# Gated cross-attention over padded memory keys with a final RMS norm

A Trainium2 kernel in raw Bass, and a series of changes to it. Each change is traced through the code, then its result is given.

The kernel handles 32 batches as four groups of eight; three groups run in a `Fori` loop and the last is unrolled. For each batch the tensor engine forms scores from projected queries, transposes the softmax numerators, attends over the memory and transposes the result, while gate and context products for 128-row tiles and query products for column units fill the gaps. Each operand of a `product` call is split into a high part, written by the scalar engine, and a low part, written by the vector or pool engine, and three partial products are summed in PSUM. The vector engine also finds maxima, forms the gated sum and applies the norm; the pool engine computes the inverse root mean square; the sync engine issues all transfers. Counting semaphores order the engines: each producer adds one per piece of work, such as a batch, a tile, a query piece or a weight chunk, or 16 per transfer, and each consumer waits for an absolute count.

## The reference

~~~python
import numpy as np
import jax
import jax.numpy as jnp
def _softmax(x, axis=-1):
    return jax.nn.softmax(x, axis=axis)
def _gelu(x):
    return jax.nn.gelu(x, approximate=True)
def _silu(x):
    return jax.nn.silu(x)
def _sigmoid(x):
    return jax.nn.sigmoid(x)
def _layernorm(x, axis=-1, eps=1e-05):
    m = jnp.mean(x, axis=axis, keepdims=True)
    v = jnp.var(x, axis=axis, keepdims=True)
    return (x - m) / jnp.sqrt(v + eps)
def _scatter_add(tgt, idx, src, axis=0):
    return tgt.at[idx].add(src)
def _segment_sum(src, seg, n):
    return jax.ops.segment_sum(src, seg, n)
kernel_name = 'mk_xattn_seq_d1_seqx_r4_bf79f8'
def setup_inputs(seed: int=0):
    np.random.seed(seed)
    _w = jnp.asarray
    def _rec_inputs():
        import jax
        import jax.numpy as jnp
        _rk = jax.random.key(seed)
        x = -0.000125 + 0.9999 * jax.random.normal(jax.random.fold_in(_rk, 1), (32, 112, 512), jnp.float32)
        _lenS = 112 - jax.random.randint(jax.random.fold_in(_rk, 7), (32,), 0, max(1, 112 // 4) + 1, jnp.int32)
        _lenS2 = 375 - jax.random.randint(jax.random.fold_in(_rk, 8), (32,), 0, max(1, 375 // 4) + 1, jnp.int32)
        _ctx_1024P = jax.random.normal(jax.random.fold_in(_rk, 11), (32, 16, 256), jnp.float32)
        _ctx_1024c = jax.random.dirichlet(jax.random.fold_in(_rk, 511), 0.3 * jnp.ones((16,), jnp.float32), (32, 375))
        _ctx_1024t = jnp.einsum('bsk,bkd->bsd', _ctx_1024c, _ctx_1024P)
        _ctx_1024t = _ctx_1024t * jax.lax.rsqrt(jnp.mean(jnp.square(_ctx_1024t)) + 1e-12) * 0.953939
        ctx_1024 = 4.13588e-05 + 0.999923 * (_ctx_1024t + 0.3 * jax.random.normal(jax.random.fold_in(_rk, 611), (32, 375, 256), jnp.float32))
        return (x, ctx_1024)
    x, ctx_1024 = _rec_inputs()
    def _L0_xattn_setup():
        import jax, jax.numpy as jnp
        import numpy as np
        EPS = 1e-06
        def _rmsnorm(x, w):
            var = jnp.mean(jnp.square(x), axis=-1, keepdims=True)
            return x * jax.lax.rsqrt(var + EPS) * w
        key = jax.random.key(seed)
        ks = jax.random.split(key, 6)
        B, N, M = (4, 1024, 512)
        d_model, memory_dim = (512, 256)
        hidden_states = jax.random.normal(ks[0], (B, N, d_model), dtype=jnp.float32)
        memory = jax.random.normal(ks[1], (B, M, memory_dim), dtype=jnp.float32)
        W_mem = jax.random.normal(ks[2], (d_model, memory_dim), dtype=jnp.float32) / np.sqrt(memory_dim)
        W_gate = jax.random.normal(ks[3], (d_model, 2 * d_model), dtype=jnp.float32) / np.sqrt(2 * d_model)
        b_gate = jax.random.normal(ks[4], (d_model,), dtype=jnp.float32) * 0.01
        norm_w = jnp.ones((d_model,), dtype=jnp.float32)
        return {'hidden_states': hidden_states, 'memory': memory, 'W_mem': W_mem, 'W_gate': W_gate, 'b_gate': b_gate, 'norm_w': norm_w}
    _L0_xattn_all = _L0_xattn_setup()
    _L0_xattn_in = {k: v for k, v in _L0_xattn_all.items() if k in ('W_mem', 'W_gate', 'b_gate', 'norm_w')}
    del _L0_xattn_all
    return {'x': x, 'ctx_1024': ctx_1024, 'L0_xattn_W_mem': _L0_xattn_in['W_mem'], 'L0_xattn_W_gate': _L0_xattn_in['W_gate'], 'L0_xattn_b_gate': _L0_xattn_in['b_gate'], 'L0_xattn_norm_w': _L0_xattn_in['norm_w']}
def reference(x, ctx_1024, L0_xattn_W_mem, L0_xattn_W_gate, L0_xattn_b_gate, L0_xattn_norm_w):
    import jax
    import jax.numpy as jnp
    def _L0_xattn_ref(hidden_states, memory, W_mem, W_gate, b_gate, norm_w):
        import jax, jax.numpy as jnp
        import numpy as np
        EPS = 1e-06
        def _rmsnorm(x, w):
            var = jnp.mean(jnp.square(x), axis=-1, keepdims=True)
            return x * jax.lax.rsqrt(var + EPS) * w
        D = hidden_states.shape[-1]
        memory_proj = jnp.einsum('bme,de->bmd', memory, W_mem)
        scores = jnp.einsum('bnd,bmd->bnm', hidden_states, memory_proj) / jnp.sqrt(jnp.float32(D))
        attn = jax.nn.softmax(scores, axis=-1)
        memory_context = jnp.einsum('bnm,bmd->bnd', attn, memory_proj)
        gate_input = jnp.concatenate([hidden_states, memory_context], axis=-1)
        gate = jax.nn.sigmoid(jnp.einsum('bnf,df->bnd', gate_input, W_gate) + b_gate)
        fused = hidden_states + gate * memory_context
        return _rmsnorm(fused, norm_w)
    x = _L0_xattn_ref(x, ctx_1024, L0_xattn_W_mem, L0_xattn_W_gate, L0_xattn_b_gate, L0_xattn_norm_w)
    return x
_drawn_inputs = setup_inputs
def setup_inputs(seed=0):
    import zlib
    import numpy as np
    out = dict(_drawn_inputs(seed))
    spreads = {'L0_xattn_norm_w': (1.0, 0.2)}
    factors = {'L0_xattn_b_gate': 50.561}
    for name, (base, spread) in spreads.items():
        noise = np.random.default_rng([zlib.crc32(name.encode()), seed]).standard_normal(out[name].shape)
        drawn = base * np.exp(spread * noise) if base else spread * noise
        out[name] = jnp.asarray(drawn.astype(out[name].dtype))
    for name, factor in factors.items():
        out[name] = (out[name] * factor).astype(out[name].dtype)
    return out
~~~

## The kernel

This version passes the check below.

~~~python
from contextlib import ExitStack
import concourse.bass as bass
from concourse import mybir
F32 = mybir.dt.float32
F32R = mybir.dt.float32r
ACT = mybir.ActivationFunctionType
ALU = mybir.AluOpType
AX = mybir.AxisListType
P = 128
BATCHES, ROWS, D = 32, 112, 512
KEYS, E = 375, 256
EPS = 1e-6
GROUP = 8
GROUPS = BATCHES // GROUP
COLS = GROUP * ROWS
TILES = COLS // P
DC, EC = D // P, E // P
KC = -(-KEYS // P)
KPAD = KC * P
KEVEN = KEYS + KEYS % 2
UNITS = [(0, 256), (256, 320), (576, 320)]
PIECES = len(UNITS) * EC
WARM_UP = 12
SPLIT_AT = (4, 6, 7)
X_SLOTS = 4
def unit_of(batch):
    end = (batch + 1) * ROWS
    return next(u for u, (c, n) in enumerate(UNITS) if end <= c + n)
def last_tile_of(unit):
    c, n = UNITS[unit]
    return (c + n - 1) // P
def x_slot_use(g, t):
    slot = t % X_SLOTS
    a_group = len(range(slot, TILES, X_SLOTS))
    return a_group * g + t // X_SLOTS + 1
def y_slot_use(g, t):
    a_group = len(range(t % 2, TILES, 2))
    return a_group * g + t // 2
def build_gated_cross_attention(nc, x_d, xT_d, mem_d, memT_d, wm_d, wmT_d, wgT_d, b_d, nw_d, out_d):
    ctx = ExitStack()
    with ctx:
        def sb(name, shape, dt=F32):
            return ctx.enter_context(nc.sbuf_tensor(name, shape, dt))
        def pb(name, shape):
            return ctx.enter_context(nc.psum_tensor(name, shape, F32))
        def sem(name):
            return ctx.enter_context(nc.semaphore(name))
        ident = sb("ident", [P, P])
        wm_raw = sb("wm_raw", [P, DC, E])
        wm_hi, wm_lo = (sb(f"wm_{s}", [P, DC, E], F32R) for s in ("hi", "lo"))
        wmT_hi, wmT_lo = (sb(f"wmT_{s}", [P, EC, D], F32R) for s in ("hi", "lo"))
        wgx_hi, wgx_lo = (sb(f"wgx_{s}", [P, DC, D], F32R) for s in ("hi", "lo"))
        wga_hi, wga_lo = (sb(f"wga_{s}", [P, EC, D], F32R) for s in ("hi", "lo"))
        wgc_hi, wgc_lo = (sb(f"wgc_{s}", [P, DC, D], F32R) for s in ("hi", "lo"))
        zeros = sb("zeros", [P, D], mybir.dt.bfloat16)
        b_gate = sb("b_gate", [P, D])
        norm_w = sb("norm_w", [P, D])
        xT_raw = sb("xT_raw", [P, DC, COLS])
        xT_hi, xT_lo = (sb(f"xT_{s}", [P, DC, COLS], F32R) for s in ("hi", "lo"))
        qT_hi, qT_lo = (sb(f"qT_{s}", [P, EC, COLS], F32R) for s in ("hi", "lo"))
        amT_hi, amT_lo = (sb(f"amT_{s}", [P, EC, COLS], F32R) for s in ("hi", "lo"))
        memT_raw = sb("memT_raw", [P, 2, EC, KEVEN])
        memT_hi, memT_lo = (sb(f"memT_{s}", [P, 2, EC, KEVEN], F32R) for s in ("hi", "lo"))
        mem_raw = sb("mem_raw", [P, 2, KC, E])
        mem_hi, mem_lo = (sb(f"mem_{s}", [P, 2, KC, E], F32R) for s in ("hi", "lo"))
        probs = sb("probs", [ROWS, 2, KPAD])
        pT_hi, pT_lo = (sb(f"pT_{s}", [P, 2, KC, ROWS], F32R) for s in ("hi", "lo"))
        am = sb("am", [ROWS, E])
        x_rows = sb("x_rows", [P, X_SLOTS, D])
        work = sb("work", [P, 8, D])
        z, h, y = work[:, 0:2], work[:, 2:4], work[:, 4:6]
        u, squares = work[:, 6], work[:, 7]
        top = sb("top", [ROWS, 2])
        shift = sb("shift", [ROWS, 2])
        total = sb("total", [ROWS, 2])
        share = sb("share", [ROWS, 2])
        meansq = sb("meansq", [P, 2])
        guarded = sb("guarded", [P, 2])
        rstd = sb("rstd", [P, 2])
        minus_half = sb("minus_half", [P, 1])
        eps = sb("eps", [P, 1])
        wgc_raw = work[:, 0:DC]
        wmT_raw = work[:, DC:DC + EC]
        wgx_raw = x_rows
        q_ps = [pb(f"q_ps{i}", [P, D]) for i in range(2)]
        score_ps = pb("score_ps", [P, D])
        pT_ps = pb("pT_ps", [P, D])
        am_bank = pb("am_bank", [P, D])
        ctx_ps = pb("ctx_ps", [P, D])
        gate_ps = [pb(f"gate_ps{i}", [P, D]) for i in range(2)]
        wga_ps = [ctx_ps, gate_ps[1]]
        scores = score_ps[0:ROWS, 0:KEVEN]
        probsT = pT_ps[:, 0:KC * ROWS].rearrange("p (c n) -> p c n", c=KC)
        am_ps = am_bank[0:ROWS, 0:E]
        amT_ps = am_bank[:, E:E + EC * ROWS].rearrange("p (c n) -> p c n", c=EC)
        wmT_loaded, vectors_loaded = sem("wmT_loaded"), sem("vectors_loaded")
        wm_loaded = [sem(f"wm_loaded{i}") for i in range(2)]
        wgx_loaded = [sem(f"wgx_loaded{i}") for i in range(2)]
        wgc_loaded = [sem(f"wgc_loaded{i}") for i in range(2)]
        x0_loaded, x0_hi_ready, x0_lo_ready = sem("x0_loaded"), sem("x0_hi_ready"), sem("x0_lo_ready")
        wgc_hi_ready, wgc_lo_ready = sem("wgc_hi_ready"), sem("wgc_lo_ready")
        zeros_ready = sem("zeros_ready")
        wm_hi_ready, wm_lo_ready = sem("wm_hi_ready"), sem("wm_lo_ready")
        wgx_hi_ready, wgx_lo_ready = sem("wgx_hi_ready"), sem("wgx_lo_ready")
        wmT_hi_ready, wmT_lo_ready = sem("wmT_hi_ready"), sem("wmT_lo_ready")
        wga_done, wga_hi_ready, wga_lo_ready = sem("wga_done"), sem("wga_hi_ready"), sem("wga_lo_ready")
        blank_ready, ident_ready, padding_ready = sem("blank_ready"), sem("ident_ready"), sem("padding_ready")
        constants_ready = sem("constants_ready")
        xT_loaded = [sem(f"xT_loaded{i}") for i in range(len(UNITS))]
        memT_loaded = [sem(f"memT_loaded{i}") for i in range(2)]
        mem_loaded = [sem(f"mem_loaded{i}") for i in range(2)]
        x_loaded = [sem(f"x_loaded{i}") for i in range(X_SLOTS)]
        y_stored = [sem(f"y_stored{i}") for i in range(2)]
        xT_hi_ready, xT_lo_ready = sem("xT_hi_ready"), sem("xT_lo_ready")
        memT_hi_ready, memT_lo_ready = sem("memT_hi_ready"), sem("memT_lo_ready")
        mem_hi_ready, mem_lo_ready = sem("mem_hi_ready"), sem("mem_lo_ready")
        q_done, q_hi_ready, q_lo_ready = sem("q_done"), sem("q_hi_ready"), sem("q_lo_ready")
        scores_done, top_ready, shift_ready = sem("scores_done"), sem("top_ready"), sem("shift_ready")
        probs_ready, share_ready = sem("probs_ready"), sem("share_ready")
        pT_done, pT_hi_ready, pT_lo_ready = sem("pT_done"), sem("pT_hi_ready"), sem("pT_lo_ready")
        am_done, am_ready = sem("am_done"), sem("am_ready")
        amT_done, amT_hi_ready, amT_lo_ready = sem("amT_done"), sem("amT_hi_ready"), sem("amT_lo_ready")
        gate_x_done, gate_done, ctx_done = sem("gate_x_done"), sem("gate_done"), sem("ctx_done")
        z_ready, tanh_ready, u_ready, h_ready = sem("z_ready"), sem("tanh_ready"), sem("u_ready"), sem("h_ready")
        meansq_ready, guarded_ready, rstd_ready = sem("meansq_ready"), sem("guarded_ready"), sem("rstd_ready")
        y_ready = sem("y_ready")
        block = ctx.enter_context(nc.Block())
        @block.sync
        def _(sp):
            def load_xT(g, unit):
                c, n = UNITS[unit]
                sp.dma_start(xT_raw[:, :, c:c + n], xT_d[g, :, :, c:c + n]).then_inc(xT_loaded[unit], 16)
            def load_memory(batch, slot):
                sp.dma_start(memT_raw[:, slot], memT_d[batch]).then_inc(memT_loaded[slot], 16)
                sp.dma_start(mem_raw[:, slot], mem_d[batch]).then_inc(mem_loaded[slot], 16)
            def load_x(tile, slot):
                sp.dma_start(x_rows[:, slot], x_d[tile]).then_inc(x_loaded[slot], 16)
            c, n = UNITS[0]
            half = DC // 2
            sp.dma_start(wm_raw[:, 0:half], wm_d[:, 0:half]).then_inc(wm_loaded[0], 16)
            sp.dma_start(xT_raw[:, 0:half, c:c + n], xT_d[0, :, 0:half, c:c + n]).then_inc(x0_loaded, 16)
            sp.dma_start(wm_raw[:, half:DC], wm_d[:, half:DC]).then_inc(wm_loaded[1], 16)
            sp.dma_start(xT_raw[:, half:DC, c:c + n], xT_d[0, :, half:DC, c:c + n]).then_inc(xT_loaded[0], 16)
            for i in range(2):
                sp.dma_start(wgc_raw[:, half * i:half * (i + 1)],
                             wgT_d[:, DC + half * i:DC + half * (i + 1)]).then_inc(wgc_loaded[i], 16)
            load_xT(0, 1)
            sp.dma_start(memT_raw[:, 0], memT_d[0]).then_inc(memT_loaded[0], 16)
            load_xT(0, 2)
            sp.dma_start(wmT_raw, wmT_d).then_inc(wmT_loaded, 16)
            for i in range(2):
                sp.dma_start(wgx_raw[:, half * i:half * (i + 1)],
                             wgT_d[:, half * i:half * (i + 1)]).then_inc(wgx_loaded[i], 16)
            sp.dma_start(mem_raw[:, 0], mem_d[0]).then_inc(mem_loaded[0], 16)
            load_memory(1, 1)
            sp.dma_start(b_gate[:], b_d.partition_broadcast(P)).then_inc(vectors_loaded, 16)
            sp.dma_start(norm_w[:], nw_d.partition_broadcast(P)).then_inc(vectors_loaded, 16)
            for slot in range(2):
                sp.sem_inc(y_stored[slot], 16)
            sp.wait_ge(wgx_lo_ready, 2)
            for t in range(X_SLOTS):
                load_x(t, t)
            def finish(g, t, last):
                sp.wait_ge(h_ready, TILES * g + t + 1)
                if t + X_SLOTS < TILES:
                    load_x(TILES * g + t + X_SLOTS, t % X_SLOTS)
                elif not last:
                    load_x(TILES * (g + 1) + t % X_SLOTS, t % X_SLOTS)
                sp.wait_ge(y_ready, TILES * g + t + 1)
                sp.dma_start(out_d[TILES * g + t], y[:, t % 2]).then_inc(y_stored[t % 2], 16)
            def group(g, last):
                for b in range(GROUP):
                    if not last or b + 2 < GROUP:
                        sp.wait_ge(memT_lo_ready, GROUP * g + b + 1)
                        sp.wait_ge(mem_lo_ready, GROUP * g + b + 1)
                        load_memory(GROUP * g + b + 2, b % 2)
                    if not last and b in (1, 3, 5):
                        unit = b // 2
                        sp.wait_ge(xT_lo_ready, len(UNITS) * g + unit + 1)
                        load_xT(g + 1, unit)
                    if b >= 3:
                        finish(g, b - 3, last)
                finish(g, TILES - 2, last)
                finish(g, TILES - 1, last)
            with sp.Fori(0, GROUPS - 1) as g:
                group(g, False)
            group(GROUPS - 1, True)
            for slot in range(2):
                sp.wait_ge(y_stored[slot], 16 * (1 + y_slot_use(GROUPS, slot)))
        @block.tensor
        def _(pe):
            def product(out, lefts, rights, first=True, last=True):
                n = 3 * len(lefts)
                i = 0
                for (l_hi, l_lo), (r_hi, r_lo) in zip(lefts, rights):
                    for left, right in ((l_hi, r_hi), (l_hi, r_lo), (l_lo, r_hi)):
                        mm = pe.matmul(out, left, right, start=first and i == 0, stop=last and i == n - 1)
                        i += 1
                return mm
            WHOLE, OPEN, CLOSE = (True, True), (True, False), (False, True)
            def chunks_of(part, n):
                first, last = part
                return range(0 if first else n // 2, n if last else n // 2)
            def q_piece(g, unit, half, part=WHOLE):
                n = EC * unit + half
                if half == 0 and part[0]:
                    pe.wait_ge(xT_hi_ready, len(UNITS) * g + unit + 1)
                    pe.wait_ge(xT_lo_ready, len(UNITS) * g + unit + 1)
                if n >= 2 and part[0]:
                    pe.wait_ge(q_lo_ready, PIECES * g + n - 1)
                c, w = UNITS[unit]
                es = slice(half * P, (half + 1) * P)
                mm = product(q_ps[n % 2][:, 0:w],
                             [(wm_hi[:, i, es], wm_lo[:, i, es]) for i in chunks_of(part, DC)],
                             [(xT_hi[:, i, c:c + w], xT_lo[:, i, c:c + w]) for i in chunks_of(part, DC)], *part)
                if part[1]:
                    mm.then_inc(q_done, 1)
            def score(g, b):
                pe.wait_ge(q_lo_ready, PIECES * g + EC * (unit_of(b) + 1))
                pe.wait_ge(memT_hi_ready, GROUP * g + b + 1)
                pe.wait_ge(memT_lo_ready, GROUP * g + b + 1)
                cols = slice(b * ROWS, (b + 1) * ROWS)
                product(scores,
                        [(qT_hi[:, c, cols], qT_lo[:, c, cols]) for c in range(EC)],
                        [(memT_hi[:, b % 2, c], memT_lo[:, b % 2, c]) for c in range(EC)]).then_inc(scores_done, 1)
            def probs_turn(g, b):
                pe.wait_ge(probs_ready, GROUP * g + b + 1)
                for c in range(KC):
                    mm = pe.transpose(probsT[:, c], probs[:, b % 2, c * P:(c + 1) * P], ident[0:ROWS, 0:ROWS])
                mm.then_inc(pT_done, 1)
            def attend(g, b):
                pe.wait_ge(pT_lo_ready, GROUP * g + b + 1)
                pe.wait_ge(mem_hi_ready, GROUP * g + b + 1)
                pe.wait_ge(mem_lo_ready, GROUP * g + b + 1)
                if b > 0:
                    pe.wait_ge(amT_lo_ready, GROUP * g + b)
                product(am_ps,
                        [(pT_hi[:, b % 2, c], pT_lo[:, b % 2, c]) for c in range(KC)],
                        [(mem_hi[:, b % 2, c], mem_lo[:, b % 2, c]) for c in range(KC)]).then_inc(am_done, 1)
            def am_turn(g, b):
                pe.wait_ge(am_ready, GROUP * g + b + 1)
                for c in range(EC):
                    mm = pe.transpose(amT_ps[:, c], am[:, c * P:(c + 1) * P], ident[0:ROWS, 0:ROWS])
                mm.then_inc(amT_done, 1)
            def gate_x(g, t, part=WHOLE):
                pe.wait_ge(wgx_lo_ready, 2 if part[1] else 1)
                if t == 1:
                    pe.wait_ge(wga_lo_ready, EC)
                if t >= 2 and part[0]:
                    pe.wait_ge(z_ready, TILES * g + t - 1)
                cols = slice(t * P, (t + 1) * P)
                mm = product(gate_ps[t % 2][:],
                             [(xT_hi[:, i, cols], xT_lo[:, i, cols]) for i in chunks_of(part, DC)],
                             [(wgx_hi[:, i], wgx_lo[:, i]) for i in chunks_of(part, DC)], part[0], False)
                if part[1]:
                    mm.then_inc(gate_x_done, 1)
            def am_columns(t, part=WHOLE):
                cols = slice(t * P, (t + 1) * P)
                return [(amT_hi[:, c, cols], amT_lo[:, c, cols]) for c in chunks_of(part, EC)]
            def gate_am(g, t):
                pe.wait_ge(amT_lo_ready, GROUP * g + t + 2)
                product(gate_ps[t % 2][:], am_columns(t),
                        [(wga_hi[:, c], wga_lo[:, c]) for c in range(EC)], first=False).then_inc(gate_done, 1)
            def context(g, t, part=WHOLE):
                pe.wait_ge(wmT_hi_ready, 1)
                pe.wait_ge(wmT_lo_ready, 1)
                if t > 0 and part[0]:
                    pe.wait_ge(u_ready, TILES * g + t)
                mm = product(ctx_ps[:], am_columns(t, part),
                             [(wmT_hi[:, c], wmT_lo[:, c]) for c in chunks_of(part, EC)], *part)
                if part[1]:
                    mm.then_inc(ctx_done, 1)
            def fillers(g, b):
                if b == 0:
                    return ([(q_piece, 1, 1)], [(gate_x, 0, OPEN)], [(q_piece, 2, 0, OPEN)])
                if b == 1:
                    return ([(q_piece, 2, 0, CLOSE), (gate_x, 0, CLOSE)], [(gate_x, 1, OPEN)], [(q_piece, 2, 1, OPEN)])
                gates = [(q_piece, 2, 1, CLOSE), (gate_x, 1, CLOSE)] if b == 2 else [(gate_x, b - 1)]
                return (gates, [(gate_am, b - 2)], [(context, b - 2, OPEN if b == GROUP - 1 else WHOLE)])
            def group(g, last):
                for b in range(GROUP):
                    after_scores, after_probs, after_am = fillers(g, b)
                    score(g, b)
                    for what, *which in after_scores:
                        what(g, *which)
                    probs_turn(g, b)
                    for what, *which in after_probs:
                        what(g, *which)
                    attend(g, b)
                    for what, *which in after_am:
                        what(g, *which)
                    am_turn(g, b)
                context(g, TILES - 2, CLOSE)
                if not last:
                    q_piece(g + 1, 0, 0)
                gate_am(g, TILES - 1)
                context(g, TILES - 1)
                if not last:
                    q_piece(g + 1, 0, 1)
                    q_piece(g + 1, 1, 0)
            pe.wait_ge(zeros_ready, 1)
            for _ in range(WARM_UP):
                pe.matmul(pT_ps[:], zeros[:, 0:P], zeros[:], start=True, stop=True)
            pe.wait_ge(wm_lo_ready, 1)
            pe.wait_ge(x0_lo_ready, 1)
            c, n = UNITS[0]
            product(q_ps[0][:, 0:n], [(wm_hi[:, i, 0:P], wm_lo[:, i, 0:P]) for i in chunks_of(OPEN, DC)],
                    [(xT_hi[:, i, c:c + n], xT_lo[:, i, c:c + n]) for i in chunks_of(OPEN, DC)], *OPEN)
            pe.wait_ge(wm_lo_ready, 2)
            pe.wait_ge(xT_lo_ready, 1)
            q_piece(0, 0, 0, CLOSE)
            q_piece(0, 0, 1)
            for c in range(EC):
                for i in range(DC):
                    pe.wait_ge(wgc_hi_ready, i + 1)
                    pe.wait_ge(wgc_lo_ready, i + 1)
                    es = slice(c * P, (c + 1) * P)
                    mm = product(wga_ps[c][:], [(wm_hi[:, i, es], wm_lo[:, i, es])], [(wgc_hi[:, i], wgc_lo[:, i])],
                                 i == 0, i == DC - 1)
                mm.then_inc(wga_done, 1)
            q_piece(0, 1, 0)
            pe.wait_ge(ident_ready, 1)
            with pe.Fori(0, GROUPS - 1) as g:
                group(g, False)
            group(GROUPS - 1, True)
        @block.scalar
        def _(act):
            def high(out, in_):
                return act.activation(out, in_, ACT.Copy)
            def split_xT(g, unit):
                c, n = UNITS[unit]
                act.wait_ge(xT_loaded[unit], 16 * (g + 1))
                high(xT_hi[:, :, c:c + n], xT_raw[:, :, c:c + n]).then_inc(xT_hi_ready, 1)
            def split_memT(g, b):
                act.wait_ge(memT_loaded[b % 2], 16 * (GROUP // 2 * g + b // 2 + 1))
                high(memT_hi[:, b % 2], memT_raw[:, b % 2]).then_inc(memT_hi_ready, 1)
            def split_mem(g, b):
                act.wait_ge(mem_loaded[b % 2], 16 * (GROUP // 2 * g + b // 2 + 1))
                high(mem_hi[:, b % 2], mem_raw[:, b % 2]).then_inc(mem_hi_ready, 1)
            def q_high(g, unit, half):
                c, w = UNITS[unit]
                n = EC * unit + half
                act.wait_ge(q_done, PIECES * g + n + 1)
                high(qT_hi[:, half, c:c + w], q_ps[n % 2][:, 0:w]).then_inc(q_hi_ready, 1)
            def exponentials(g, b):
                act.wait_ge(shift_ready, GROUP * g + b + 1)
                act.activation(probs[:, b % 2, 0:KEYS], scores[:, 0:KEYS], ACT.Exp,
                               bias=shift[:, b % 2:b % 2 + 1], scale=D ** -0.5,
                               accum_out=total[:, b % 2:b % 2 + 1]).then_inc(probs_ready, 1)
            def square(g, t):
                act.wait_ge(h_ready, TILES * g + t + 1)
                act.activation(squares, h[:, t % 2], ACT.Square, scale=D ** -0.5,
                               accum_out=meansq[:, t % 2:t % 2 + 1]).then_inc(meansq_ready, 1)
            def tanh(g, t):
                act.wait_ge(z_ready, TILES * g + t + 1)
                act.activation(z[:, t % 2], z[:, t % 2], ACT.Tanh, scale=0.5).then_inc(tanh_ready, 1)
            half = DC // 2
            c, n = UNITS[0]
            act.wait_ge(wm_loaded[0], 16)
            high(wm_hi[:, 0:half], wm_raw[:, 0:half]).then_inc(wm_hi_ready, 1)
            act.wait_ge(x0_loaded, 16)
            high(xT_hi[:, 0:half, c:c + n], xT_raw[:, 0:half, c:c + n]).then_inc(x0_hi_ready, 1)
            act.wait_ge(wm_loaded[1], 16)
            high(wm_hi[:, half:DC], wm_raw[:, half:DC]).then_inc(wm_hi_ready, 1)
            act.wait_ge(xT_loaded[0], 16)
            high(xT_hi[:, half:DC, c:c + n], xT_raw[:, half:DC, c:c + n]).then_inc(xT_hi_ready, 1)
            def wga_high(c):
                act.wait_ge(wga_done, c + 1)
                high(wga_hi[:, c], wga_ps[c][:]).then_inc(wga_hi_ready, 1)
            def wgx_high(i):
                act.wait_ge(wgx_loaded[i], 16)
                high(wgx_hi[:, half * i:half * (i + 1)],
                     wgx_raw[:, half * i:half * (i + 1)]).then_inc(wgx_hi_ready, 1)
            for i in range(DC):
                act.wait_ge(wgc_loaded[i // half], 16)
                high(wgc_hi[:, i], wgc_raw[:, i]).then_inc(wgc_hi_ready, 1)
                if i == half - 1:
                    q_high(0, 0, 0)
            q_high(0, 0, 1)
            split_xT(0, 1)
            split_memT(0, 0)
            wga_high(0)
            split_xT(0, 2)
            act.wait_ge(wmT_loaded, 16)
            high(wmT_hi[:], wmT_raw).then_inc(wmT_hi_ready, 1)
            wga_high(1)
            wgx_high(0)
            q_high(0, 1, 0)
            wgx_high(1)
            split_mem(0, 0)
            act.wait_ge(padding_ready, 1)
            def group(g, last):
                for b in range(GROUP):
                    ahead = not last or b + 1 < GROUP
                    after = (g, b + 1) if b + 1 < GROUP else (g + 1, 0)
                    if ahead:
                        split_memT(*after)
                    exponentials(g, b)
                    if b > 0 and ahead:
                        split_mem(*after)
                    if b >= 3:
                        square(g, b - 3)
                    if b in (1, 2):
                        q_high(g, 2, b - 1)
                    act.wait_ge(pT_done, GROUP * g + b + 1)
                    high(pT_hi[:, b % 2], probsT).then_inc(pT_hi_ready, 1)
                    if b == 0:
                        q_high(g, 1, 1)
                        split_mem(*after)
                    if not last and b in SPLIT_AT:
                        unit = SPLIT_AT.index(b)
                        act.wait_ge(gate_x_done, TILES * g + last_tile_of(unit) + 1)
                        split_xT(g + 1, unit)
                    act.wait_ge(share_ready, GROUP * g + b + 1)
                    act.wait_ge(am_done, GROUP * g + b + 1)
                    act.activation(am[:], am_ps, ACT.Copy,
                                   scale=share[:, b % 2:b % 2 + 1]).then_inc(am_ready, 1)
                    if b >= 2:
                        tanh(g, b - 2)
                    act.wait_ge(amT_done, GROUP * g + b + 1)
                    high(amT_hi[:, :, b * ROWS:(b + 1) * ROWS], amT_ps).then_inc(amT_hi_ready, 1)
                square(g, TILES - 2)
                if not last:
                    q_high(g + 1, 0, 0)
                tanh(g, TILES - 1)
                if not last:
                    q_high(g + 1, 0, 1)
                square(g, TILES - 1)
                if not last:
                    q_high(g + 1, 1, 0)
            with act.Fori(0, GROUPS - 1) as g:
                group(g, False)
            group(GROUPS - 1, True)
        @block.vector
        def _(dve):
            def low(out, in_, high):
                return dve.tensor_tensor(out, in_, high.bitcast(F32), ALU.subtract)
            def q_low(g, unit, half):
                c, w = UNITS[unit]
                n = EC * unit + half
                dve.wait_ge(q_hi_ready, PIECES * g + n + 1)
                low(qT_lo[:, half, c:c + w], q_ps[n % 2][:, 0:w],
                    qT_hi[:, half, c:c + w]).then_inc(q_lo_ready, 1)
            def maximum(g, b):
                s = slice(b % 2, b % 2 + 1)
                dve.wait_ge(scores_done, GROUP * g + b + 1)
                dve.tensor_reduce(top[:, s], scores[:, 0:KEYS], AX.X, ALU.max).then_inc(top_ready, 1)
                dve.wait_ge(top_ready, GROUP * g + b + 1)
                dve.tensor_scalar(shift[:, s], top[:, s], -D ** -0.5, None, ALU.mult).then_inc(shift_ready, 1)
            def shares(g, b):
                s = slice(b % 2, b % 2 + 1)
                dve.wait_ge(probs_ready, GROUP * g + b + 1)
                dve.reciprocal(share[:, s], total[:, s]).then_inc(share_ready, 1)
            def pT_low(g, b):
                dve.wait_ge(pT_hi_ready, GROUP * g + b + 1)
                low(pT_lo[:, b % 2], probsT, pT_hi[:, b % 2]).then_inc(pT_lo_ready, 1)
            def amT_low(g, b):
                cols = slice(b * ROWS, (b + 1) * ROWS)
                dve.wait_ge(amT_hi_ready, GROUP * g + b + 1)
                low(amT_lo[:, :, cols], amT_ps, amT_hi[:, :, cols]).then_inc(amT_lo_ready, 1)
            def add_bias(g, t):
                dve.wait_ge(vectors_loaded, 32)
                dve.wait_ge(gate_done, TILES * g + t + 1)
                dve.tensor_tensor(z[:, t % 2], gate_ps[t % 2][:], b_gate[:], ALU.add).then_inc(z_ready, 1)
            def gate_context(g, t):
                dve.wait_ge(tanh_ready, TILES * g + t + 1)
                dve.wait_ge(ctx_done, TILES * g + t + 1)
                dve.scalar_tensor_tensor(out=u, in0=z[:, t % 2], scalar=1.0, in1=ctx_ps[:],
                                         op0=ALU.add, op1=ALU.mult).then_inc(u_ready, 1)
            def fuse(g, t):
                dve.wait_ge(x_loaded[t % X_SLOTS], 16 * x_slot_use(g, t))
                dve.wait_ge(u_ready, TILES * g + t + 1)
                dve.scalar_tensor_tensor(out=h[:, t % 2], in0=u, scalar=0.5, in1=x_rows[:, t % X_SLOTS],
                                         op0=ALU.mult, op1=ALU.add).then_inc(h_ready, 1)
            def norm(g, t):
                dve.wait_ge(rstd_ready, TILES * g + t + 1)
                dve.wait_ge(y_stored[t % 2], 16 * (y_slot_use(g, t) + 1))
                dve.scalar_tensor_tensor(out=y[:, t % 2], in0=h[:, t % 2], scalar=rstd[:, t % 2:t % 2 + 1],
                                         in1=norm_w[:], op0=ALU.mult, op1=ALU.mult).then_inc(y_ready, 1)
            dve.memset(zeros[:], 0.0).then_inc(zeros_ready, 1)
            dve.memset(probs[:, :, KEYS:KPAD], 0.0).then_inc(padding_ready, 1)
            dve.memset(minus_half[:], -0.5).then_inc(constants_ready, 1)
            dve.memset(eps[:], EPS).then_inc(constants_ready, 1)
            half = DC // 2
            c, n = UNITS[0]
            dve.wait_ge(wm_hi_ready, 1)
            low(wm_lo[:, 0:half], wm_raw[:, 0:half], wm_hi[:, 0:half]).then_inc(wm_lo_ready, 1)
            dve.wait_ge(x0_hi_ready, 1)
            low(xT_lo[:, 0:half, c:c + n], xT_raw[:, 0:half, c:c + n],
                xT_hi[:, 0:half, c:c + n]).then_inc(x0_lo_ready, 1)
            dve.wait_ge(wm_hi_ready, 2)
            low(wm_lo[:, half:DC], wm_raw[:, half:DC], wm_hi[:, half:DC]).then_inc(wm_lo_ready, 1)
            dve.wait_ge(xT_hi_ready, 1)
            low(xT_lo[:, half:DC, c:c + n], xT_raw[:, half:DC, c:c + n],
                xT_hi[:, half:DC, c:c + n]).then_inc(xT_lo_ready, 1)
            def wga_low(c):
                dve.wait_ge(wga_hi_ready, c + 1)
                low(wga_lo[:, c], wga_ps[c][:], wga_hi[:, c]).then_inc(wga_lo_ready, 1)
            def wgx_low(i):
                dve.wait_ge(wgx_hi_ready, i + 1)
                low(wgx_lo[:, half * i:half * (i + 1)], wgx_raw[:, half * i:half * (i + 1)],
                    wgx_hi[:, half * i:half * (i + 1)]).then_inc(wgx_lo_ready, 1)
            for i in range(DC):
                dve.wait_ge(wgc_hi_ready, i + 1)
                low(wgc_lo[:, i], wgc_raw[:, i], wgc_hi[:, i]).then_inc(wgc_lo_ready, 1)
                if i == half:
                    q_low(0, 0, 0)
            q_low(0, 0, 1)
            c, n = UNITS[1]
            dve.wait_ge(xT_hi_ready, 2)
            low(xT_lo[:, :, c:c + n], xT_raw[:, :, c:c + n], xT_hi[:, :, c:c + n]).then_inc(xT_lo_ready, 1)
            wga_low(0)
            dve.wait_ge(wmT_hi_ready, 1)
            low(wmT_lo[:], wmT_raw, wmT_hi[:]).then_inc(wmT_lo_ready, 1)
            wga_low(1)
            wgx_low(0)
            wgx_low(1)
            def group(g, last):
                for b in range(GROUP):
                    if b >= 3:
                        gate_context(g, b - 3)
                    if b >= 1:
                        amT_low(g, b - 1)
                    maximum(g, b)
                    if b == 0:
                        q_low(g, 1, 0)
                    if b >= 3:
                        fuse(g, b - 3)
                    shares(g, b)
                    pT_low(g, b)
                    if b == 0:
                        q_low(g, 1, 1)
                    if b in (1, 2):
                        q_low(g, 2, b - 1)
                    if b >= 2:
                        add_bias(g, b - 2)
                    if b >= 3:
                        norm(g, b - 3)
                amT_low(g, GROUP - 1)
                gate_context(g, TILES - 2)
                fuse(g, TILES - 2)
                if not last:
                    q_low(g + 1, 0, 0)
                add_bias(g, TILES - 1)
                norm(g, TILES - 2)
                gate_context(g, TILES - 1)
                fuse(g, TILES - 1)
                if not last:
                    q_low(g + 1, 0, 1)
                norm(g, TILES - 1)
            with dve.Fori(0, GROUPS - 1) as g:
                group(g, False)
            group(GROUPS - 1, True)
        @block.gpsimd
        def _(pool):
            def low(out, in_, high):
                return pool.tensor_tensor(out, in_, high.bitcast(F32), ALU.subtract)
            def split_xT(g, unit):
                c, n = UNITS[unit]
                pool.wait_ge(xT_hi_ready, len(UNITS) * g + unit + 1)
                low(xT_lo[:, :, c:c + n], xT_raw[:, :, c:c + n], xT_hi[:, :, c:c + n]).then_inc(xT_lo_ready, 1)
            def split_memT(g, b):
                pool.wait_ge(memT_hi_ready, GROUP * g + b + 1)
                low(memT_lo[:, b % 2], memT_raw[:, b % 2], memT_hi[:, b % 2]).then_inc(memT_lo_ready, 1)
            def split_mem(g, b):
                pool.wait_ge(mem_hi_ready, GROUP * g + b + 1)
                low(mem_lo[:, b % 2], mem_raw[:, b % 2], mem_hi[:, b % 2]).then_inc(mem_lo_ready, 1)
            def inverse_rms(g, t):
                s = slice(t % 2, t % 2 + 1)
                pool.wait_ge(meansq_ready, TILES * g + t + 1)
                pool.tensor_tensor(guarded[:, s], meansq[:, s], eps[:], ALU.add).then_inc(guarded_ready, 1)
                pool.wait_ge(guarded_ready, TILES * g + t + 1)
                pool.tensor_tensor(rstd[:, s], guarded[:, s], minus_half[:], ALU.pow).then_inc(rstd_ready, 1)
            pool.memset(ident[:], 0.0).then_inc(blank_ready, 1)
            pool.wait_ge(blank_ready, 1)
            pool.affine_select(out=ident[:], in_=ident[:], compare_op=ALU.not_equal, fill=1.0, base=0,
                               pattern=[[-1, P]], channel_multiplier=1).then_inc(ident_ready, 1)
            pool.wait_ge(constants_ready, 2)
            split_memT(0, 0)
            split_mem(0, 0)
            pool.wait_ge(xT_lo_ready, 2)
            split_xT(0, 2)
            def group(g, last):
                for b in range(GROUP):
                    ahead = not last or b + 1 < GROUP
                    after = (g, b + 1) if b + 1 < GROUP else (g + 1, 0)
                    if ahead:
                        split_memT(*after)
                    if b >= 3:
                        inverse_rms(g, b - 3)
                    if ahead:
                        split_mem(*after)
                    if not last and b in SPLIT_AT:
                        split_xT(g + 1, SPLIT_AT.index(b))
                inverse_rms(g, TILES - 2)
                inverse_rms(g, TILES - 1)
            with pool.Fori(0, GROUPS - 1) as g:
                group(g, False)
            group(GROUPS - 1, True)
def kernel(x, ctx_1024, L0_xattn_W_mem, L0_xattn_W_gate, L0_xattn_b_gate, L0_xattn_norm_w):
    import numpy as np
    import concourse.bacc as bacc
    from concourse.bass_utils import run_bass_kernel_spmd
    x, memory, w_mem, w_gate, b_gate, norm_w = (
        np.asarray(a) for a in (x, ctx_1024, L0_xattn_W_mem, L0_xattn_W_gate, L0_xattn_b_gate, L0_xattn_norm_w))
    def chunked(a):
        *lead, rows, n = a.shape
        return np.ascontiguousarray(np.swapaxes(a.reshape(*lead, rows // P, P, n), -3, -2))
    def padded(a, axis, size):
        width = [(0, 0)] * a.ndim
        width[axis] = (0, size - a.shape[axis])
        return np.pad(a, width)
    arrays = {
        "x": np.ascontiguousarray(x.reshape(GROUPS * TILES, P, D)),
        "xT": chunked(np.swapaxes(x.reshape(GROUPS, COLS, D), 1, 2)),
        "mem": chunked(padded(memory, 1, KPAD)),
        "memT": chunked(padded(np.swapaxes(memory, 1, 2), 2, KEVEN)),
        "wm": chunked(w_mem),
        "wmT": chunked(w_mem.T),
        "wgT": chunked(w_gate.T),
        "b": np.ascontiguousarray(b_gate),
        "nw": np.ascontiguousarray(norm_w),
    }
    nc = bacc.Bacc("TRN2", target_bir_lowering=False, num_devices=1)
    args = [nc.dram_tensor(f"in_{n}", a.shape, F32, kind="ExternalInput").ap() for n, a in arrays.items()]
    out = nc.dram_tensor("out", (GROUPS * TILES, P, D), F32, kind="ExternalOutput").ap()
    build_gated_cross_attention(nc, *args, out)
    r = run_bass_kernel_spmd(nc, [{f"in_{n}": a for n, a in arrays.items()}], core_ids=[0])
    return r.results[0]["out"].reshape(BATCHES, ROWS, D)
~~~

## The check

Each version is built for the chip and then run in the instruction-level simulator with its race detector on. The run must end, and the outputs must be finite and agree with the reference within bounds. A version can fail by a data race (a PSUM bank conflict among them), a semaphore race, a deadlock, NaN or inf, wrong values, a read of memory that it has not written, or a refusal by the build. The simulator fills memory that was never written with NaN and refuses most reads of bytes that still belong to an earlier tile.

## Change 1, to the kernel above

~~~diff
--- before.py
+++ after.py
@@ -318,6 +318,7 @@
                     mm = product(wga_ps[c][:], [(wm_hi[:, i, es], wm_lo[:, i, es])], [(wgc_hi[:, i], wgc_lo[:, i])],
                                  i == 0, i == DC - 1)
                 mm.then_inc(wga_done, 1)
+            score(0, 0)
             q_piece(0, 1, 0)
             pe.wait_ge(ident_ready, 1)
             with pe.Fori(0, GROUPS - 1) as g:
~~~

The change adds a call to `score(0, 0)` on the tensor queue before `q_piece(0, 1, 0)`, while `group` keeps its own `score(g, b)` for every batch. Two things are to be checked: whether the count of `scores_done` that `maximum` waits for still belongs to the batch it reads, and whether each write of `score_ps` is ordered against the reads by `maximum` and `exponentials`.

Start-up now runs `score(0, 0)` and `group` runs it again; each call ends in `.then_inc(scores_done, 1)`. `maximum(0, 0)` waits for `GROUP * g + b + 1` = 1, which the start-up call alone supplies. The group's `score(0, 0)` brings the count to 2 and `score(0, 1)` to 3. Every wait is thus released one product early; `maximum(0, 1)`, waiting for 2, is released by batch 0's second product.

`score(g, b + 1)` is held behind the reads of batch b because `probs_turn(g, b)` first waits for `probs_ready`. Between the two `score(0, 0)` calls the tensor queue holds only `q_piece(0, 1, 0)` and the `ident_ready` wait. The second call's own waits are `q_lo_ready` at 2 and `memT_hi_ready` and `memT_lo_ready` at 1, all met for the first call.

So nothing makes that second write wait for `maximum(0, 0)`, and a count of 1 does not make `maximum(0, 0)` wait for it. The vector engine's `tensor_reduce` reads `score_ps` while matmuls may be rewriting the same bank on partitions 0 to 111. Two engines in one bank and quadrant collide on the chip too.

Verdict: it fails with a data race.

Result: the version failed with a data race.

~~~text
PsumBankConflict: PSUM bank conflict (core 0): DVE READ(score_ps) and the earlier PE WRITE(score_ps) both use PSUM bank 2, partitions 0-31, and nothing orders them: the earlier instruction is PE instruction #84 and engine DVE is only synchronized with PE instructions through #78. Two engines may not access one 2048-byte PSUM bank within the same 32-partition quadrant at the same time, reads included and whether or not their bytes overlap (here partitions 0-111 on PE and 0-111 on DVE): the bank is one single-ported RAM per partition and the hardware does not arbitrate. On trn2 the NEFF runs to completion and NRT reports TRAINIUM_NC_ERROR_TYPE_PSUM_COLLISION (NRT_EXEC_COMPLETED_WITH_ERR, code 1004), a colliding read can return corrupted data and a colliding Activation or DVE write is mostly dropped; measured for every pairing of a PE write, an Activation read or write and a DVE read or write in one block, clean across quadrants and across banks. Order the two with a semaphore wait, or put them on different banks. (neuron-cc's scheduler fences such pairs, in a pass concourse does not run; Tile serializes the accesses to each PSUM bank.)
[cut]
~~~

## Change 2, to the kernel above

~~~diff
--- before.py
+++ after.py
@@ -21,7 +21,7 @@
 UNITS = [(0, 256), (256, 320), (576, 320)]
 PIECES = len(UNITS) * EC
 WARM_UP = 12
-SPLIT_AT = (4, 6, 7)
+SPLIT_AT = (4, 6)
 X_SLOTS = 4
 def unit_of(batch):
     end = (batch + 1) * ROWS
@@ -146,13 +146,13 @@
                              wgT_d[:, DC + half * i:DC + half * (i + 1)]).then_inc(wgc_loaded[i], 16)
             load_xT(0, 1)
             sp.dma_start(memT_raw[:, 0], memT_d[0]).then_inc(memT_loaded[0], 16)
-            load_xT(0, 2)
-            sp.dma_start(wmT_raw, wmT_d).then_inc(wmT_loaded, 16)
             for i in range(2):
                 sp.dma_start(wgx_raw[:, half * i:half * (i + 1)],
                              wgT_d[:, half * i:half * (i + 1)]).then_inc(wgx_loaded[i], 16)
+            sp.dma_start(wmT_raw, wmT_d).then_inc(wmT_loaded, 16)
             sp.dma_start(mem_raw[:, 0], mem_d[0]).then_inc(mem_loaded[0], 16)
             load_memory(1, 1)
+            load_xT(0, 2)
             sp.dma_start(b_gate[:], b_d.partition_broadcast(P)).then_inc(vectors_loaded, 16)
             sp.dma_start(norm_w[:], nw_d.partition_broadcast(P)).then_inc(vectors_loaded, 16)
             for slot in range(2):
@@ -272,10 +272,11 @@
                     mm.then_inc(ctx_done, 1)
             def fillers(g, b):
                 if b == 0:
-                    return ([(q_piece, 1, 1)], [(gate_x, 0, OPEN)], [(q_piece, 2, 0, OPEN)])
+                    return ([(q_piece, 1, 1)], [(gate_x, 0, OPEN)], [(gate_x, 0, CLOSE)])
                 if b == 1:
-                    return ([(q_piece, 2, 0, CLOSE), (gate_x, 0, CLOSE)], [(gate_x, 1, OPEN)], [(q_piece, 2, 1, OPEN)])
-                gates = [(q_piece, 2, 1, CLOSE), (gate_x, 1, CLOSE)] if b == 2 else [(gate_x, b - 1)]
+                    return ([(gate_x, 1, OPEN), (q_piece, 2, 0, OPEN)],
+                            [(q_piece, 2, 0, CLOSE), (q_piece, 2, 1, OPEN)], [(q_piece, 2, 1, CLOSE)])
+                gates = [(gate_x, 1, CLOSE)] if b == 2 else [(gate_x, b - 1)]
                 return (gates, [(gate_am, b - 2)], [(context, b - 2, OPEN if b == GROUP - 1 else WHOLE)])
             def group(g, last):
                 for b in range(GROUP):
@@ -380,33 +381,33 @@
             split_xT(0, 1)
             split_memT(0, 0)
             wga_high(0)
-            split_xT(0, 2)
+            wgx_high(0)
+            wgx_high(1)
+            wga_high(1)
             act.wait_ge(wmT_loaded, 16)
             high(wmT_hi[:], wmT_raw).then_inc(wmT_hi_ready, 1)
-            wga_high(1)
-            wgx_high(0)
             q_high(0, 1, 0)
-            wgx_high(1)
             split_mem(0, 0)
             act.wait_ge(padding_ready, 1)
             def group(g, last):
                 for b in range(GROUP):
                     ahead = not last or b + 1 < GROUP
                     after = (g, b + 1) if b + 1 < GROUP else (g + 1, 0)
-                    if ahead:
+                    if b > 0 and ahead:
                         split_memT(*after)
                     exponentials(g, b)
                     if b > 0 and ahead:
                         split_mem(*after)
                     if b >= 3:
                         square(g, b - 3)
-                    if b in (1, 2):
-                        q_high(g, 2, b - 1)
+                    if b == 2:
+                        q_high(g, 2, 1)
                     act.wait_ge(pT_done, GROUP * g + b + 1)
                     high(pT_hi[:, b % 2], probsT).then_inc(pT_hi_ready, 1)
                     if b == 0:
                         q_high(g, 1, 1)
-                        split_mem(*after)
+                        split_xT(g, 2)
+                        split_memT(*after)
                     if not last and b in SPLIT_AT:
                         unit = SPLIT_AT.index(b)
                         act.wait_ge(gate_x_done, TILES * g + last_tile_of(unit) + 1)
@@ -415,10 +416,14 @@
                     act.wait_ge(am_done, GROUP * g + b + 1)
                     act.activation(am[:], am_ps, ACT.Copy,
                                    scale=share[:, b % 2:b % 2 + 1]).then_inc(am_ready, 1)
+                    if b == 0:
+                        split_mem(*after)
                     if b >= 2:
                         tanh(g, b - 2)
                     act.wait_ge(amT_done, GROUP * g + b + 1)
                     high(amT_hi[:, :, b * ROWS:(b + 1) * ROWS], amT_ps).then_inc(amT_hi_ready, 1)
+                    if b == 1:
+                        q_high(g, 2, 0)
                 square(g, TILES - 2)
                 if not last:
                     q_high(g + 1, 0, 0)
@@ -441,6 +446,10 @@
                 dve.wait_ge(q_hi_ready, PIECES * g + n + 1)
                 low(qT_lo[:, half, c:c + w], q_ps[n % 2][:, 0:w],
                     qT_hi[:, half, c:c + w]).then_inc(q_lo_ready, 1)
+            def xT_low(g, unit):
+                c, n = UNITS[unit]
+                dve.wait_ge(xT_hi_ready, len(UNITS) * g + unit + 1)
+                low(xT_lo[:, :, c:c + n], xT_raw[:, :, c:c + n], xT_hi[:, :, c:c + n]).then_inc(xT_lo_ready, 1)
             def maximum(g, b):
                 s = slice(b % 2, b % 2 + 1)
                 dve.wait_ge(scores_done, GROUP * g + b + 1)
@@ -506,15 +515,13 @@
                 if i == half:
                     q_low(0, 0, 0)
             q_low(0, 0, 1)
-            c, n = UNITS[1]
-            dve.wait_ge(xT_hi_ready, 2)
-            low(xT_lo[:, :, c:c + n], xT_raw[:, :, c:c + n], xT_hi[:, :, c:c + n]).then_inc(xT_lo_ready, 1)
+            xT_low(0, 1)
             wga_low(0)
+            wgx_low(0)
+            wgx_low(1)
+            wga_low(1)
             dve.wait_ge(wmT_hi_ready, 1)
             low(wmT_lo[:], wmT_raw, wmT_hi[:]).then_inc(wmT_lo_ready, 1)
-            wga_low(1)
-            wgx_low(0)
-            wgx_low(1)
             def group(g, last):
                 for b in range(GROUP):
                     if b >= 3:
@@ -530,8 +537,10 @@
                     pT_low(g, b)
                     if b == 0:
                         q_low(g, 1, 1)
-                    if b in (1, 2):
-                        q_low(g, 2, b - 1)
+                        xT_low(g, 2)
+                    if b == 2:
+                        q_low(g, 2, 0)
+                        q_low(g, 2, 1)
                     if b >= 2:
                         add_bias(g, b - 2)
                     if b >= 3:
@@ -578,8 +587,6 @@
             pool.wait_ge(constants_ready, 2)
             split_memT(0, 0)
             split_mem(0, 0)
-            pool.wait_ge(xT_lo_ready, 2)
-            split_xT(0, 2)
             def group(g, last):
                 for b in range(GROUP):
                     ahead = not last or b + 1 < GROUP
~~~

The change splits the third unit of `xT` inside its own group, with `xT_low` on the vector engine, and reorders start-up loads, splits and fillers to suit. Two things are to be checked: whether `xT_lo_ready`, now raised by `xT_low` and the pool's `split_xT`, counts units in the order its waiters assume, and whether `split_xT(g, 2)` overwrites `xT_hi` only after the preceding group's `gate_x` reads.

Only the scalar engine raises `xT_hi_ready`, in the order of the units. Each raise of `xT_lo_ready` waits for its own number there: the vector engine supplies 1, 2 and 3, the pool 4 and 5, the vector engine 6. Pool's 4 needs `split_xT(1, 0)`, which waits for `gate_x_done` at 2; `gate_x(0, 1)` closes in batch 2, behind `q_piece(0, 2, 0)` and its wait for `xT_lo_ready` at 3. The vector engine's 6 follows `maximum(1, 0)`, whose score stands behind `q_piece(1, 1, 0)` and its wait for 5. Later groups shift by 3, so each count names the intended unit.

`split_xT(1, 2)` follows `act.wait_ge(pT_done, GROUP * g + b + 1)`, which is 9 there. Columns 576 to 895 are read by tiles 4 to 6, and `gate_x(0, 6)` is a filler of batch 7, issued before the transposes that give the ninth `pT_done`. The Trainium skill's TensorE page states that matmuls complete in program order, so those reads are over. `xT_low(1, 2)` waits for `xT_hi_ready` at 6, which gives `xT_lo` the same order.

Verdict: it passes the check.

Result: the version passed the check.

## Change 3, to the kernel above

~~~diff
--- before.py
+++ after.py
@@ -135,6 +135,9 @@
                 sp.dma_start(mem_raw[:, slot], mem_d[batch]).then_inc(mem_loaded[slot], 16)
             def load_x(tile, slot):
                 sp.dma_start(x_rows[:, slot], x_d[tile]).then_inc(x_loaded[slot], 16)
+            def load_wgx(i):
+                sp.dma_start(wgx_raw[:, half * i:half * (i + 1)],
+                             wgT_d[:, half * i:half * (i + 1)]).then_inc(wgx_loaded[i], 16)
             c, n = UNITS[0]
             half = DC // 2
             sp.dma_start(wm_raw[:, 0:half], wm_d[:, 0:half]).then_inc(wm_loaded[0], 16)
@@ -144,14 +147,13 @@
             for i in range(2):
                 sp.dma_start(wgc_raw[:, half * i:half * (i + 1)],
                              wgT_d[:, DC + half * i:DC + half * (i + 1)]).then_inc(wgc_loaded[i], 16)
+            sp.dma_start(memT_raw[:, 0], memT_d[0]).then_inc(memT_loaded[0], 16)
             load_xT(0, 1)
-            sp.dma_start(memT_raw[:, 0], memT_d[0]).then_inc(memT_loaded[0], 16)
+            load_wgx(0)
+            sp.dma_start(mem_raw[:, 0], mem_d[0]).then_inc(mem_loaded[0], 16)
             load_xT(0, 2)
             sp.dma_start(wmT_raw, wmT_d).then_inc(wmT_loaded, 16)
-            for i in range(2):
-                sp.dma_start(wgx_raw[:, half * i:half * (i + 1)],
-                             wgT_d[:, half * i:half * (i + 1)]).then_inc(wgx_loaded[i], 16)
-            sp.dma_start(mem_raw[:, 0], mem_d[0]).then_inc(mem_loaded[0], 16)
+            load_wgx(1)
             load_memory(1, 1)
             sp.dma_start(b_gate[:], b_d.partition_broadcast(P)).then_inc(vectors_loaded, 16)
             sp.dma_start(norm_w[:], nw_d.partition_broadcast(P)).then_inc(vectors_loaded, 16)
@@ -280,7 +282,8 @@
             def group(g, last):
                 for b in range(GROUP):
                     after_scores, after_probs, after_am = fillers(g, b)
-                    score(g, b)
+                    if b > 0:
+                        score(g, b)
                     for what, *which in after_scores:
                         what(g, *which)
                     probs_turn(g, b)
@@ -298,6 +301,7 @@
                 if not last:
                     q_piece(g + 1, 0, 1)
                     q_piece(g + 1, 1, 0)
+                    score(g + 1, 0)
             pe.wait_ge(zeros_ready, 1)
             for _ in range(WARM_UP):
                 pe.matmul(pT_ps[:], zeros[:, 0:P], zeros[:], start=True, stop=True)
@@ -318,6 +322,7 @@
                     mm = product(wga_ps[c][:], [(wm_hi[:, i, es], wm_lo[:, i, es])], [(wgc_hi[:, i], wgc_lo[:, i])],
                                  i == 0, i == DC - 1)
                 mm.then_inc(wga_done, 1)
+            score(0, 0)
             q_piece(0, 1, 0)
             pe.wait_ge(ident_ready, 1)
             with pe.Fori(0, GROUPS - 1) as g:
@@ -377,25 +382,27 @@
                 if i == half - 1:
                     q_high(0, 0, 0)
             q_high(0, 0, 1)
+            split_memT(0, 0)
             split_xT(0, 1)
-            split_memT(0, 0)
             wga_high(0)
+            wgx_high(0)
+            split_mem(0, 0)
+            wga_high(1)
+            exponentials(0, 0)
             split_xT(0, 2)
+            q_high(0, 1, 0)
             act.wait_ge(wmT_loaded, 16)
             high(wmT_hi[:], wmT_raw).then_inc(wmT_hi_ready, 1)
-            wga_high(1)
-            wgx_high(0)
-            q_high(0, 1, 0)
             wgx_high(1)
-            split_mem(0, 0)
             act.wait_ge(padding_ready, 1)
             def group(g, last):
                 for b in range(GROUP):
                     ahead = not last or b + 1 < GROUP
                     after = (g, b + 1) if b + 1 < GROUP else (g + 1, 0)
-                    if ahead:
+                    if b > 0 and ahead:
                         split_memT(*after)
-                    exponentials(g, b)
+                    if b > 0:
+                        exponentials(g, b)
                     if b > 0 and ahead:
                         split_mem(*after)
                     if b >= 3:
@@ -405,6 +412,7 @@
                     act.wait_ge(pT_done, GROUP * g + b + 1)
                     high(pT_hi[:, b % 2], probsT).then_inc(pT_hi_ready, 1)
                     if b == 0:
+                        split_memT(*after)
                         q_high(g, 1, 1)
                         split_mem(*after)
                     if not last and b in SPLIT_AT:
@@ -428,6 +436,7 @@
                 square(g, TILES - 1)
                 if not last:
                     q_high(g + 1, 1, 0)
+                    exponentials(g + 1, 0)
             with act.Fori(0, GROUPS - 1) as g:
                 group(g, False)
             group(GROUPS - 1, True)
@@ -510,10 +519,12 @@
             dve.wait_ge(xT_hi_ready, 2)
             low(xT_lo[:, :, c:c + n], xT_raw[:, :, c:c + n], xT_hi[:, :, c:c + n]).then_inc(xT_lo_ready, 1)
             wga_low(0)
+            wgx_low(0)
+            wga_low(1)
+            maximum(0, 0)
+            q_low(0, 1, 0)
             dve.wait_ge(wmT_hi_ready, 1)
             low(wmT_lo[:], wmT_raw, wmT_hi[:]).then_inc(wmT_lo_ready, 1)
-            wga_low(1)
-            wgx_low(0)
             wgx_low(1)
             def group(g, last):
                 for b in range(GROUP):
@@ -521,9 +532,8 @@
                         gate_context(g, b - 3)
                     if b >= 1:
                         amT_low(g, b - 1)
-                    maximum(g, b)
-                    if b == 0:
-                        q_low(g, 1, 0)
+                    if b > 0:
+                        maximum(g, b)
                     if b >= 3:
                         fuse(g, b - 3)
                     shares(g, b)
@@ -547,6 +557,8 @@
                 fuse(g, TILES - 1)
                 if not last:
                     q_low(g + 1, 0, 1)
+                    maximum(g + 1, 0)
+                    q_low(g + 1, 1, 0)
                 norm(g, TILES - 1)
             with dve.Fori(0, GROUPS - 1) as g:
                 group(g, False)
~~~

The change moves each group's first score, maximum and exponentials ahead of the group, into the start-up or the preceding group's tail, and reorders start-up loads and splits. Two things are to be checked: whether the padding columns of `probs` are zero before `probs_turn(0, 0)`, with `exponentials(0, 0)` now ahead of the `padding_ready` wait, and whether the four engines' new queue orders contain no circular wait.

The memset of `probs[:, :, KEYS:KPAD]` writes columns 375 to 383; `exponentials` writes 0 to 374. `probs_turn(0, 0)` waits for `probs_ready` at 1, raised by `exponentials(0, 0)`, which waits for `shift_ready` from `maximum(0, 0)`. On the vector queue seventeen operations stand between that memset and the `tensor_scalar` raising `shift_ready`. The Trainium skill gives VectorE a strict FIFO queue, and reports that one intervening operation already removes a stale same-engine read. The padding is therefore zero before the transpose, without the scalar engine's wait.

At start-up `score(0, 0)` needs `q_lo_ready` at 2 and both `memT` counts at 1; `split_memT(0, 0)` precedes `wga_high(0)`, and the pool splits it first. `maximum(0, 0)` stands behind `wga_low(1)`, fed by `wga_high(1)`, which is ahead of `exponentials(0, 0)`. `q_high(0, 1, 0)` then answers `q_low(0, 1, 0)`.

In the tail, `score(g + 1, 0)` needs `q_low(g + 1, 0, 1)`, which precedes `maximum(g + 1, 0)`. `square(g, TILES - 1)` precedes `exponentials(g + 1, 0)`, so the final `norm` gets its `rstd`. Each of these waits points to an earlier entry, and no circle forms.

Verdict: it passes the check.

Result: the version passed the check.
